# A change to a kernel

A Trainium2 kernel in raw Bass. Each change is traced through the code before it is run; then its result is given, and at the end why.

## The inputs

From the reference program:

~~~python
kernel_name = 'mk_conv_attn_hybrid_d4_conv_nchw1024_r4_160d8e'
~~~

The reference program's inputs, by name, type and shape:

~~~text
x: float32 [16, 256, 14, 14]
L0_conv_w1: float32 [64, 256, 1, 1]
L0_conv_b1: float32 [64]
L0_conv_g1: float32 [64]
L0_conv_be1: float32 [64]
L0_conv_w2: float32 [64, 64, 3, 3]
L0_conv_b2: float32 [64]
L0_conv_g2: float32 [64]
L0_conv_be2: float32 [64]
L0_conv_w3: float32 [256, 64, 1, 1]
L0_conv_b3: float32 [256]
L0_conv_g3: float32 [256]
L0_conv_be3: float32 [256]
L0_conv_residual_scale: float32 [1]
L1_conv_Wf: float32 [64, 256]
L1_conv_bf: float32 [64]
L1_conv_gf: float32 [64]
L1_conv_btf: float32 [64]
L1_conv_mf: float32 [64]
L1_conv_vf: float32 [64]
L1_conv_Wg: float32 [64, 256]
L1_conv_bg: float32 [64]
L1_conv_gg: float32 [64]
L1_conv_btg: float32 [64]
L1_conv_mg: float32 [64]
L1_conv_vg: float32 [64]
L1_conv_Wh: float32 [64, 256]
L1_conv_bh: float32 [64]
L1_conv_Wv: float32 [256, 64]
L1_conv_bv: float32 [256]
L2_attn_w_attn: float32 [256, 768]
L2_attn_b_attn: float32 [768]
L2_attn_w_proj: float32 [256, 256]
L2_attn_b_proj: float32 [256]
L2_ffn_norm_w: float32 [256]
L2_ffn_wq: float32 [256, 512]
L2_ffn_keys: float32 [8, 64, 2, 32]
L2_ffn_expert_down: float32 [4096, 256]
L2_ffn_expert_up: float32 [4096, 256]
L3_attn_Wq: float32 [256, 128]
L3_attn_Wk: float32 [256, 128]
L3_attn_Wv: float32 [256, 128]
L3_attn_Wout: float32 [128, 256]
L3_attn_bout: float32 [256]
L3_ffn_router_w: float32 [256, 8]
L3_ffn_w1: float32 [8, 256, 1024]
L3_ffn_b1: float32 [8, 1024]
L3_ffn_w2: float32 [8, 1024, 256]
L3_ffn_b2: float32 [8, 256]
~~~

## The kernel

This version passes the check below. Parts that the changes do not touch are left out, as marked.

~~~python
import concourse.bass as bass
from concourse import mybir
from contextlib import ExitStack
F32 = mybir.dt.float32
BF16 = mybir.dt.bfloat16
U32 = mybir.dt.uint32
ALU = mybir.AluOpType
ACT = mybir.ActivationFunctionType
LN_EXP = "natural_log_exp_and_others"
AX_X = mybir.AxisListType.X
LN_EPS, RMS_EPS = 1e-5, 1e-5
P = 128
B, C, HI, WI = 16, 256, 14, 14
HW = HI * WI
NT = B * HW
KC = C // P
TH = HW // 2
def wait(eng, semaphore, value):
    if isinstance(value, int) and value <= 0:
        return
    eng.wait_ge(semaphore, value)
# ... lines 22 to 28 left out
        self.eng, self.sem = eng, semaphore
        self.base, self.k, self.start, self.per = 0, 0, 0, None
    def turn(self, n, units=1):
        if isinstance(n, int) and n == 0:
            self.start, self.k = self.k, 0
            self.base = self.start
        else:
            if self.per is None:
                self.per = self.k
            assert self.k == self.per and self.per % units == 0
            self.base, self.k = self.start + n * (self.per // units), 0
    def step(self, ins):
        ins.then_inc(self.sem, 1)
        self.k += 1
    def wait(self, but=0):
        self.eng.wait_ge(self.sem, self.base + self.k - but)
# ... lines 45 to 55 left out
    def sb(self, name, shape, dt=F32):
        return self.ctx.enter_context(self.nc.sbuf_tensor(f"{self.name}_{name}", shape, dt))
    def ps(self, name, shape=(P, 512), dt=F32):
        return self.ctx.enter_context(self.nc.psum_tensor(f"{self.name}_{name}_ps", list(shape), dt))
    def sem(self, name):
        s = self.nc.alloc_semaphore(f"{self.name}_{name}")
        self.sems.append(s)
        return s
# ... lines 64 to 67 left out
def constants(nc, S):
    ident = S.sb("ident", [P, P])
    mean_w = S.sb("mean_w", [P, P])
    filled, done = S.sem("filled"), S.sem("ident_done")
    with nc.Block() as block:
        @block.gpsimd
        def _(pool):
# ... lines 75 to 77 left out
            nc.gpsimd.affine_select(out=ident[:, :], in_=ident[:, :], compare_op=ALU.not_equal, fill=1.0,
                                    base=0, pattern=[[-1, P]], channel_multiplier=1).then_inc(done, 1)
            pool.wait_ge(done, 2)
    return ident, mean_w
def layer_norm(nc, name, x, xn, mean_w, eps, norm_w=None, rms_eps=None, copy_dram=None):
    N = 392
    var_scale = 1.0 if norm_w is None else 1.0 + rms_eps
    with Scope(nc, name) as S:
# ... lines 86 to 134 left out
        def _(act):
            act.preload_act_table_set(LN_EXP)
            def body(i):
# ... lines 138 to 142 left out
                for p in range(2):
# ... lines 144 to 146 left out
                    nc.scalar.activation(lnv[p][:, :], var_ps[p][:, 0:N], ACT.Ln, scale=var_scale,
                                         bias=eps_col[:, 0:1]).then_inc(ln_ready, 1)
# ... lines 149 to 153 left out
        def _(dve):
# ... lines 155 to 169 left out
            def scale(n, p):
# ... lines 171 to 196 left out
def l0_conv(nc, x_dram, w, x, ident):
    MID = 64
# ... lines 199 to 210 left out
    with Scope(nc, "l0") as S:
# ... lines 212 to 236 left out
        scale, shift, off = S.sb("scale", [P, 4]), S.sb("shift", [P, 4]), S.sb("off", [P, 4])
# ... lines 238 to 250 left out
        LOW, HIGH = slice(0, MID), slice(MID, P)
# ... lines 252 to 273 left out
        def _(pool):
# ... lines 275 to 278 left out
            for d in (0, MID, -MID):
                pool.wait_ge(half_in, {0: 1, MID: 2, -MID: 3}[d])
                nc.gpsimd.affine_select(out=half_sum[:, :], in_=half_sum[:, :], compare_op=ALU.not_equal, fill=0.5,
                                        base=d, pattern=[[-1, P]], channel_multiplier=1).then_inc(half_in, 1)
# ... lines 283 to 345 left out
        def _(act):
# ... lines 347 to 356 left out
            for j, c in enumerate(ORDER):
                dst = padded_rows(c)[LOW, :, 1:1 + HI, 1:1 + WI]
# ... lines 359 to 457 left out
def l1_attention(nc, x, expert_in, out_rows, w, ident):
    MID = 64
    EPS = 1e-5
    SCALE = MID ** -0.5
    with Scope(nc, "l1") as S:
# ... lines 463 to 471 left out
        scale, shift, tmp = S.sb("scale", [MID, 2]), S.sb("shift", [MID, 2]), S.sb("tmp", [MID, 2])
# ... lines 473 to 487 left out
        w_in, consts, w_turned, w_ready = S.sem("w_in"), S.sem("consts"), S.sem("w_turned"), S.sem("w_ready")
# ... lines 489 to 531 left out
        def _(pe):
# ... lines 533 to 561 left out
            def turn(n, p):
                pe.wait_ge(pn_ready, n + 1)
                wait(pe, pt_ready, n - 1)
                for t in range(2):
                    for u in range(2):
                        mm = nc.tensor.transpose(pt_ps[p][0:TH, u * HW + t * TH:u * HW + (t + 1) * TH], pn[p][:, t, u * TH:(u + 1) * TH],
                                                 ident[0:TH, 0:TH])
                mm.then_inc(t_done, 1)
# ... lines 570 to 592 left out
        def _(act):
# ... lines 594 to 600 left out
            def inputs_out(n, p):
                act.wait_ge(fg_done, n + 1)
                wait(act, s_done, n - 1)
                for j in range(2):
                    ins = nc.scalar.activation(fg[p][:, j, :], a_ps[p][0:MID, j * HW:(j + 1) * HW], ACT.Relu,
                                               scale=scale[:, j:j + 1], bias=shift[:, j:j + 1])
# ... lines 607 to 615 left out
            def both(i, last):
                for p in range(2):
# ... lines 618 to 620 left out
                    for t in range(2):
                        ins = nc.scalar.activation(ex[p][:, t, :], s_ps[p][0:TH, t * HW:(t + 1) * HW], ACT.Exp, scale=SCALE,
                                                   bias=nm[p][:, t:t + 1], accum_out=total[p][:, t:t + 1])
# ... lines 624 to 678 left out
def attention(nc, name, x, mean_w, ident, heads, causal, q_scale, out_scale, load_w, w_out, b_qkv, b_out):
# ... lines 680 to 712 left out
    with Scope(nc, name) as S:
# ... lines 714 to 747 left out
        w_ready, b_done, b_ready = S.sem("w_ready"), S.sem("b_done"), S.sem("b_ready")
# ... lines 749 to 818 left out
        def _(pool):
# ... lines 820 to 832 left out
            def constants_in():
# ... lines 834 to 839 left out
                nc.gpsimd.affine_select(out=mask_s[:, :, :], in_=mask_s[:, :, :], compare_op=ALU.is_ge, fill=-1e30,
                                        base=0, pattern=[[0, 4], [-1, TH]], channel_multiplier=1).then_inc(consts, 1)
# ... lines 842 to 863 left out
        def _(pe):
# ... lines 865 to 957 left out
            for n in range(-LEAD_N, B + 1):
# ... lines 959 to 973 left out
                if n == 0:
                    pe.wait_ge(filled, 2 * NB)
                    if b_qkv is not None:
                        pe.wait_ge(b_ready, 1)
# ... lines 978 to 1004 left out
        def _(act):
# ... lines 1006 to 1010 left out
            def rstd_of(i):
                act.wait_ge(var_done, i + 1)
                nc.scalar.activation(lnv[:, :], ln_ps[:, 256:256 + HW], ACT.Ln, bias=eps_col[:, 0:1]).then_inc(ln_read, 1)
                act.wait_ge(ln_read, i + 1)
                wait(act, normed, i)
                nc.scalar.activation(rstd[:, :], lnv[:, :], ACT.Exp, scale=-0.5).then_inc(rstd_ready, 1)
            def projected(a, s):
                act.wait_ge((q_done, k_done)[s], a + 1)
                wait(act, cut[s], a)
                scale = (q_scale, 1.0)[s]
                if b_qkv is None:
                    nc.scalar.activation(full[s][:, :], io_ps[s][:, 0:MT * HW], ACT.Copy, scale=scale).then_inc(full_ready[s], 1)
                else:
                    for m in range(MT):
                        ins = nc.scalar.activation(full[s][:, m * HW:(m + 1) * HW], io_ps[s][:, m * HW:(m + 1) * HW], ACT.Identity,
                                                   scale=scale, bias=(bq, bk)[s][:, m:m + 1])
# ... lines 1027 to 1036 left out
            def inverse_sums(n, b):
# ... lines 1038 to 1043 left out
                nc.scalar.activation(rinv[e % 2][:, :], lns[:, :], ACT.Exp, scale=-1.0).then_inc(rinv_ready, 1)
# ... lines 1045 to 1055 left out
            ins.then_inc(w_ready, 1)
# ... lines 1057 to 1082 left out
        def _(dve):
            chain = Chain(dve, own)
            def centre(i):
                dve.wait_ge(mean_done, i + 1)
                wait(dve, v_done, i - 1)
                nc.vector.tensor_tensor(xn[i % 2][:, :, :], image(x, i), ln_ps[:, 0:HW].unsqueeze(1).broadcast_to([P, KC, HW]),
                                        ALU.subtract).then_inc(centred, 1)
            def scale(i):
                dve.wait_ge(rstd_ready, i + 1)
                nc.vector.tensor_tensor(xn[i % 2][:, :, :], xn[i % 2][:, :, :], rstd[:, :].unsqueeze(1).broadcast_to([P, KC, HW]),
                                        ALU.mult).then_inc(normed, 1)
# ... lines 1094 to 1100 left out
            def cut_rest(a, s):
# ... lines 1102 to 1104 left out
                nc.vector.tensor_tensor(pieces[s][:, 2, :], rest[s][:, :], pieces[s][:, 1, :], ALU.subtract).then_inc(cut[s], 1)
            def cut_max(n):
# ... lines 1107 to 1112 left out
                nc.vector.scalar_tensor_tensor(mrow[n % 2][:, 1, :], top, -1.0, mrow[n % 2][:, 0, :], ALU.mult, ALU.subtract).then_inc(m_cut, 1)
# ... lines 1114 to 1121 left out
            def normalize(n, b):
# ... lines 1123 to 1125 left out
                nc.vector.scalar_tensor_tensor(o[n % 2][:, b, :], o_ps[:, 0:HW], out_scale, rinv[e % 2][:, :], ALU.mult, ALU.mult).then_inc(o_ready, 1)
            def add_out(n):
                dve.wait_ge(proj_done, n + 1)
                for k in range(KC):
                    ins = nc.vector.scalar_tensor_tensor(image(x, n)[:, k, :], io_ps[1][:, k * HW:(k + 1) * HW], bo[:, k:k + 1],
                                                         image(x, n)[:, k, :], ALU.add, ALU.add)
                ins.then_inc(x_done, 1)
# ... lines 1133 to 1137 left out
            ins.then_inc(w_ready, 1)
            for n in range(-LEAD_N, B + 1):
                i_n, a, s = n + LEAD_N, n + LEAD_A, n + LEAD_S
                if n == -1:
                    dve.wait_ge(c_in, 16 * n_c)
                    if b_qkv is not None:
                        dve.wait_ge(b_done, 1)
                        nc.vector.scalar_tensor_tensor(bo[:, :], o_ps[:, 0:KC], out_scale, bo[:, :], ALU.mult, ALU.add).then_inc(b_ready, 1)
                        dve.wait_ge(b_ready, 1)
# ... lines 1147 to 1186 left out
def peer_ffn(nc, x, xn_dram, mean_w, w, ident):
    NH, NK, DK, TOP = 8, 64, 32, 16
    G16 = 2 * NH
    NP = NH * TOP
    TT = 128
    NTILE = 2
    CT = NTILE * TT
    NCHUNK = NT // CT
    HH, PP = NTILE * NH, NTILE * NP
    J = 32
    HT = TT // 2
    NHB = 2 * NTILE
    GT = HT // 4
    R = 4
# ... lines 1201 to 1205 left out
    with Scope(nc, "peer") as S:
# ... lines 1207 to 1209 left out
        oh_a = [S.sb(f"oh_a{p}", [P, HT, P], BF16) for p in range(2)]
        oh_h = [S.sb(f"oh_h{p}", [P, HT, J], BF16) for p in range(2)]
        oh_l = [S.sb(f"oh_l{p}", [P, HT, J], BF16) for p in range(2)]
# ... lines 1213 to 1222 left out
        starts_b, ranks_b = S.sb("starts_b", [TT, TOP, TOP], BF16), S.sb("ranks_b", [TT, TOP, TOP], BF16)
        flat = [oh_a[p][0:TT, :, :].rearrange("t r k -> t (r k)") for p in range(2)]
        sel = [flat[p][:, 0:TOP * PP].rearrange("t (a k) -> t a k", a=TOP) for p in range(2)]
        def behind(p, word, words, dt):
            o = TOP * PP + 2 * word
            return flat[p][:, o:o + 2 * words].bitcast(dt)
        t1, t2, t3 = (behind(0, i * PP, PP, F32) for i in range(3))
        bits, col = behind(0, 3 * PP, PP, U32), behind(0, 4 * PP, PP, U32)
        pos_b, col_b = behind(0, 5 * PP, PP // 2, BF16), behind(0, 5 * PP + PP // 2, PP // 2, BF16)
        f16 = behind(0, 6 * PP, PP, F32).rearrange("t (h a) -> t h a", a=TOP)
        p16 = behind(0, 7 * PP, PP, U32).rearrange("t (h a) -> t h a", a=TOP)
# ... lines 1234 to 1240 stand in the diff
        sim_ps = [S.ps(f"sim{p}") for p in range(2)]
        tr_ps, out_ps = S.ps("tr"), S.ps("out")
        w_in, d_in, w_turned = S.sem("w_in"), S.sem("d_in"), S.sem("w_turned")
# ... lines 1244 to 1257 stand in the diff
        xn = up[:, :, :].rearrange("p j d -> p (j d)")[:, 0:KC * NT].rearrange("p (k t) -> p k t", k=KC)
        room = dt[:, :, :, :].rearrange("p k j e -> p (k j e)")
        def spot(o, n=1):
            return room[:, o * N:(o + n) * N]
        sq = [spot(2 * p, 2).rearrange("p (k t) -> p k t", k=KC) for p in range(2)]
        xs, ss, lnv, rs = ([spot(4 + 2 * i + p) for p in range(2)] for i in range(4))
        eps_col, nw = room[:, 12 * N:12 * N + 1], room[:, 12 * N + 1:12 * N + 1 + KC]
        mean_ps, var_ps = x_ps[0:2], x_ps[2:4]
        summed, mean_ready, centred, squared = S.sem("summed"), S.sem("mean_ready"), S.sem("centred"), S.sem("squared")
        sq_summed, var_ready, ln_ready, rs_ready = S.sem("sq_summed"), S.sem("var_ready"), S.sem("ln_ready"), S.sem("rs_ready")
        normed, stored, nw_loaded, eps_set = S.sem("normed"), S.sem("stored"), S.sem("nw_loaded"), S.sem("eps_set")
# ... lines 1269 to 1275 stand in the diff
            return dram.rearrange("(i h j) d -> h i j d", h=2, j=J)[h]
        def chunks(eng, chunk):
            for p in range(2):
                chunk(p, p, CT, CT)
            with eng.Fori(1, NCHUNK // 2 - 1) as i:
                for p in range(2):
                    chunk(2 * i + p, p, CT, CT)
            for p in range(2):
                chunk(NCHUNK - 2 + p, p, CT, CT if p == 0 else REST)
            chunk(NCHUNK, 0, REST, 0)
        def tile_rows(tokens):
            return [min(TT, tokens - t0) for t0 in range(0, tokens, TT)]
        @block.sync
        def _(sp):
# ... lines 1290 to 1306 left out
            for p in range(2):
                sp.dma_start(xc[p][:, :, :], xn_dram[:, :, p * CT:(p + 1) * CT].rearrange("k p t -> p k t")).then_inc(xc_in[p], 16)
# ... lines 1309 to 1315 left out
            def body(i):
                for p in range(2):
                    n = 2 * i + p
                    sp.wait_ge(h_done, NPAIR * (n + 1))
                    sp.dma_start(xc[p][:, :, :], xn_dram[:, :, bass.ds((n + 2) * CT, CT)].rearrange("k p t -> p k t")).then_inc(xc_in[p], 16)
            steps(sp, NCHUNK // 2 - 1, body)
            sp.wait_ge(h_done, NPAIR * (NCHUNK - 1))
            sp.dma_start(xc[0][:, :, 0:REST], xn_dram[:, :, NCHUNK * CT:NT].rearrange("k p t -> p k t")).then_inc(xc_in[0], 16)
        @block.gpsimd
        def _(pool):
            nc.gpsimd.iota(iota_f[:, :], [[1, P]], base=0, channel_multiplier=0,
                           allow_small_or_imprecise_dtypes=True).then_inc(iota_done, 1)
            nc.gpsimd.iota(ranks_b[:, :, :], [[1, TOP], [0, TOP]], base=0, channel_multiplier=0,
                           allow_small_or_imprecise_dtypes=True).then_inc(iota_done, 1)
# ... lines 1330 to 1335 stand in the diff
                v = v16[:, :, :].rearrange("t (h w) a -> t w h a", w=2)
                o = 0
                for a0, na, nb in CAND:
                    out = cv[:, hs, o:o + na * nb]
                    v1, v2 = v[:, 0, hs, a0:a0 + na], v[:, 1, hs, 0:nb]
                    if na == 1:
                        v1 = v1.broadcast_to([TT, NH, nb])
                    elif nb == 1:
                        v2 = v2.broadcast_to([TT, NH, na])
                    else:
                        out = out.rearrange("t h (a b) -> t h a b", a=na)
                        v1 = v1.unsqueeze(3).broadcast_to([TT, NH, na, nb])
                        v2 = v2.unsqueeze(2).broadcast_to([TT, NH, na, nb])
                    nc.gpsimd.tensor_tensor(out, v1, v2, ALU.add).then_inc(cand_ready, 1)
                    o += na * nb
            def index_steps(n):
                nc.gpsimd.tensor_copy(i16f, i16[:, :, :]).then_inc(i16_copied, 1)
                pool.wait_ge(i16_copied, n + 1)
                for half in range(2):
                    entries = i16f.rearrange("t (h w) a -> t w a h", w=2)[:, half, :, :]
                    nc.gpsimd.tensor_tensor(step16[:, half, 1:TOP, :], entries[:, 1:TOP, :], entries[:, 0:TOP - 1, :],
                                            ALU.subtract).then_inc(steps_ready, 1)
                    nc.gpsimd.tensor_copy(step16[:, half, 0, :], entries[:, 0, :]).then_inc(steps_ready, 1)
            def weigh(n, jp, cols):
# ... lines 1360 to 1368 stand in the diff
                for jp in range(NPAIR):
                    weigh(n, jp, now)
                    if jp in tables:
# ... lines 1372 to 1377 stand in the diff
            def mean(n):
                pe.wait_ge(summed, n + 1)
                wait(pe, centred, n - 1)
                nc.tensor.matmul(mean_ps[n % 2][:, 0:N], mean_w[:, :], xs[n % 2], start=True, stop=True).then_inc(mean_ready, 1)
# ... lines 1382 to 1385 left out
            def queries(n, p, cols):
                if isinstance(n, int) and n == 0:
                    pe.wait_ge(normed, 1)
                    source = xn
                else:
# ... lines 1391 to 1396 stand in the diff
                                              source[:, k, 0:cols], start=(k == 0), stop=(k == KC - 1))
                mm.then_inc(q_done, 1)
            def scores(n, t, rows):
                pe.wait_ge(q_ready, n + 1)
                if t > 0:
                    pe.wait_ge(sim_ready, NTILE * n + t)
                for m in range(4):
                    mm = nc.tensor.matmul(sim_ps[m // 2][0:rows, (m % 2) * 4 * NK:(m % 2 + 1) * 4 * NK], qt[:, m, t * TT:t * TT + rows],
                                          keys_b[:, m, :], start=True, stop=True)
                mm.then_inc(sim_done, 1)
            def hidden(n, p, cols):
                for jp in range(NPAIR):
                    b = jp % 4
                    if jp < 4:
                        pe.wait_ge(m_copied, 4 * NHB * n + 4 * (cols // HT) - 3 + jp)
                    else:
                        pe.wait_ge(gelu_done, NPAIR * n + jp - 3)
                    for jj in range(2):
                        for k in range(KC):
# ... lines 1416 to 1430 stand in the diff
                    else:
                        pe.wait_ge(m_copied, 4 * NHB * n + 4 * (hb - 1) + q + 1)
                    for i in range(GT):
                        t = q * GT + i
                        nc.tensor.matmul(x_ps[q][:, i * J:(i + 1) * J], oh_a[hb % 2][:, t, :], oh_h[hb % 2][:, t, :], start=True, stop=False)
                        mm = nc.tensor.matmul(x_ps[q][:, i * J:(i + 1) * J], oh_a[hb % 2][:, t, :], oh_l[hb % 2][:, t, :], start=False, stop=True)
                    mm.then_inc(m_done, 1)
            def experts_out(n, cols, next_rows):
                wait(pe, x_done, n)
                for m in range(KC):
                    for j in range(J):
                        if m == 0 and j % 2 == 0:
# ... lines 1443 to 1452 stand in the diff
            mm.then_inc(w_turned, 1)
            for n in range(2):
                mean(n)
            for n in range(NLN):
# ... lines 1457 to 1459 left out
                if n == 1:
                    queries(0, 0, CT)
# ... lines 1462 to 1468 left out
            for s in range(J // JS):
                pe.wait_ge(d_in, 32 * (s + 1))
                for r in range(4):
# ... lines 1472 to 1474 left out
                    for jj in range(2):
                        for k in range(KC):
                            j = 2 * r + jj
                            mm = nc.tensor.transpose(x_ps[i % 4][:, (2 * jj + k) * P:(2 * jj + k + 1) * P],
                                                     stage[s % 2][:, j * C + k * P:j * C + (k + 1) * P], ident[:, :])
# ... lines 1480 to 1487 stand in the diff
                    scatter(n, hb)
                    if hb == 0 and then > 0:
                        queries(n + 1, 1 - p, then)
                    if 0 < hb <= len(next_rows):
                        scores(n + 1, hb - 1, next_rows[hb - 1])
                hidden(n, p, now)
                experts_out(n, now, next_rows)
            chunks(pe, chunk)
        @block.scalar
        def _(act):
# ... lines 1498 to 1502 left out
            def root(n):
                act.wait_ge(var_ready, n + 1)
                nc.scalar.activation(lnv[n % 2], var_ps[n % 2][:, 0:N], ACT.Ln, scale=1.0 + RMS_EPS, bias=eps_col).then_inc(ln_ready, 1)
                act.wait_ge(ln_ready, n + 1)
                wait(act, normed, n - 1)
                nc.scalar.activation(rs[n % 2], lnv[n % 2], ACT.Exp, scale=-0.5).then_inc(rs_ready, 1)
# ... lines 1509 to 1514 left out
            def score_out(n, t, rows):
                act.wait_ge(sim_done, NTILE * n + t + 1)
                for b in range(2):
                    ins = nc.scalar.activation(sc[t][0:rows, 8 * b:8 * b + 8, :], sim_ps[b][0:rows, :].rearrange("p (g k) -> p g k", g=8), ACT.Copy)
                ins.then_inc(sim_ready, 1)
# ... lines 1520 to 1532 left out
            for i in range(16):
                act.wait_ge(w_turned, i + 2)
                nc.scalar.activation(dt[:, :, 2 * i:2 * i + 2, :].rearrange("p k j e -> p j k e"),
                                     x_ps[i % 4][:, :].rearrange("p (j k e) -> p j k e", j=2, k=KC), ACT.Copy).then_inc(w_out, 1)
            def scattered(n, hb):
                for q in range(4):
                    act.wait_ge(m_done, 4 * NHB * n + 4 * hb + q + 1)
                    ts = slice(hb * HT + q * GT, hb * HT + (q + 1) * GT)
                    nc.scalar.activation(g[:, :, ts], x_ps[q][:, 0:GT * J].rearrange("p (t j) -> p j t", j=J), ACT.Copy).then_inc(m_copied, 1)
            def hidden_out(n, cols):
                for jp in range(NPAIR):
                    act.wait_ge(h_done, NPAIR * n + jp + 1)
# ... lines 1545 to 1573 stand in the diff
            def add_halves(n):
                wait(dve, mean_ready, n - 1)
                xt = tok(x, n)
                nc.vector.tensor_tensor(xs[n % 2], xt[:, 0, :], xt[:, 1, :], ALU.add).then_inc(summed, 1)
            def centre(n):
                dve.wait_ge(mean_ready, n + 1)
                nc.vector.tensor_tensor(tok(xn, n), tok(x, n), mean_ps[n % 2][:, 0:N].unsqueeze(1).broadcast_to([P, KC, N]),
                                        ALU.subtract).then_inc(centred, 1)
            def add_squares(n):
                dve.wait_ge(squared, n + 1)
                wait(dve, var_ready, n - 1)
                nc.vector.tensor_tensor(ss[n % 2], sq[n % 2][:, 0, :], sq[n % 2][:, 1, :], ALU.add).then_inc(sq_summed, 1)
            def scale(n):
# ... lines 1587 to 1596 left out
            for i in range(NLN // 2):
# ... lines 1598 to 1607 left out
                if i == 1:
                    dve.wait_ge(w_turned, 1)
                    dve.wait_ge(iota_done, TOP + 3)
# ... lines 1611 to 1661 left out
            def top_halves(n, t, rows):
                dve.wait_ge(sim_ready, NTILE * n + t + 1)
                nc.vector.memset(pad[:, 1 + t:2 + t], 0.0)
                groups = slice(t * G16, (t + 1) * G16)
                top16(v16[0:rows, groups, :], i16[0:rows, groups, :], [sc[t][0:rows, q, :] for q in range(G16)])
                chain.wait()
                nc.vector.memset(pad[:, 3 + t:4 + t], 0.0).then_inc(halves_done, 1)
            def make_codes(n, tiles):
                rows = tiles[0]
                chain.wait()
                wait(dve, m_done, 4 * NHB * n)
                for t in range(len(tiles)):
                    dve.wait_ge(cand_ready, len(CAND) * (NTILE * n + t + 1))
# ... lines 1675 to 1687 stand in the diff
                chain.step(nc.vector.tensor_scalar(t2, pos_b, 40.0, -4.0, ALU.is_ge, ALU.mult))
                chain.step(nc.vector.tensor_scalar(t3, pos_b, 56.0, -3.0, ALU.is_ge, ALU.mult))
                reached(0, pos_b, starts_b)
                chain.wait(but=1)
                chain.step(nc.vector.tensor_tensor(t1, t1, t2, ALU.add))
# ... lines 1693 to 1696 left out
                chain.step(nc.vector.scalar_tensor_tensor(bits, t1, 15.0, t3, ALU.add, ALU.add))
# ... lines 1698 to 1710 left out
                fold(0, 1, i1)
                chain.wait(but=1)
                times_steps(1)
                for size in (H, H // 2, H // 4, 1):
                    chain.wait()
                    fold(1, size, i2)
                chain.wait()
# ... lines 1718 to 1747 stand in the diff
                nc.vector.tensor_tensor(xs, xs, out_ps[:, 0:KC * CT].rearrange("p (k t) -> p k t", k=KC)[:, :, 0:cols], ALU.add).then_inc(x_done, 1)
            for t in range(NTILE):
                top_halves(0, t, TT)
            make_codes(0, tile_rows(CT))
            def chunk(n, p, now, then):
# ... lines 1753 to 1766 stand in the diff
                    make_codes(n + 1, tile_rows(then))
            chunks(dve, chunk)
            add_out(NCHUNK, REST)
def moe_ffn(nc, x, expert_in, out_rows, y_dram, mean_w, w, ident):
    E, F = 8, 1024
    CAP = NT // E
    NTILES = -(-NT // P)
# ... lines 1774 to 1782 left out
    with Scope(nc, "moe") as S:
# ... lines 1784 to 1788 left out
        rows = S.sb("rows", [P, NTILES, CW])
# ... lines 1790 to 1795 left out
        before = [S.sb(f"before{p}", [P, PAD + NTILES, E]) for p in range(2)]
        count, picked, base = S.sb("count", [P, NTILES, E]), S.sb("picked", [P, NTILES]), S.sb("base", [P, NTILES])
# ... lines 1798 to 1810 left out
        bank = [S.ps(f"b{q}") for q in range(8)]
# ... lines 1812 to 1820 left out
        scored, turned, own, var_ready = S.sem("scored"), S.sem("turned"), S.sem("own"), S.sem("var_ready")
# ... lines 1822 to 1874 left out
        def _(pool):
            nc.gpsimd.memset(ones[:, :], 1.0).then_inc(consts, 1)
            nc.gpsimd.iota(e_num[:, :, :], [[0, NTILES], [1, E]], base=0, channel_multiplier=0,
                           allow_small_or_imprecise_dtypes=True).then_inc(consts, 1)
            nc.gpsimd.iota(spare[:, :], [[P, NTILES]], base=NT, channel_multiplier=1,
                           allow_small_or_imprecise_dtypes=True).then_inc(consts, 1)
            nc.gpsimd.iota(vacant[:, :, :], [[CAP, E], [ST, 4]], base=NT + 1, channel_multiplier=1,
                           allow_small_or_imprecise_dtypes=True).then_inc(consts, 1)
# ... lines 1883 to 1885 left out
            nc.gpsimd.affine_select(out=tri[:, :], in_=ones[:, :], compare_op=ALU.is_ge, fill=0.0,
                                    base=0, pattern=[[1, P]], channel_multiplier=-1).then_inc(consts, 1)
# ... lines 1888 to 1901 left out
        def _(pe):
# ... lines 1903 to 1907 left out
            nc.tensor.transpose(bank[5][:, E * KF:E * KF + E * KC], b2_rows[:, :], ident[0:E * KC, 0:E * KC]).then_inc(b1_turned, 1)
            for g in range(NG):
# ... lines 1910 to 1914 left out
                for j in group(g):
# ... lines 1916 to 1918 left out
                    mm.then_inc(turned, 1)
# ... lines 1920 to 1986 left out
        def _(act):
# ... lines 1988 to 1990 left out
            nc.scalar.activation(b2[:, :], bank[5][:, E * KF:E * KF + E * KC], ACT.Copy).then_inc(b1_ready, 1)
            for g in range(NG):
# ... lines 1993 to 1995 left out
                nc.scalar.activation(lnv[:, a:b], mv[:, a:b, 1], ACT.Ln, bias=eps_col[:, 0:1]).then_inc(ln_ready, 1)
                act.wait_ge(ln_ready, g + 1)
                nc.scalar.activation(rs[:, a:b], lnv[:, a:b], ACT.Exp, scale=-0.5).then_inc(rs_ready, 1)
# ... lines 1999 to 2010 left out
            def experts(i, last):
                for p in range(2):
                    e = 2 * i + p
                    wait(act, y_done, KC * (e - 1))
                    for f in range(KF):
                        act.wait_ge(h_done, KF * e + f + 1)
                        nc.scalar.activation(h[p][:, f, :], a_ps[f % 4][:, 0:CAP], ACT.Relu, bias=b1[:, bass.ds(e * KF + f, 1)]).then_inc(h_ready, 1)
# ... lines 2018 to 2025 left out
        def _(dve):
# ... lines 2027 to 2033 left out
            nc.vector.tensor_tensor(centred[:, :, :], router[:, :, :], col_mean[:, :].unsqueeze(1).broadcast_to([P, KC, E]),
                                    ALU.subtract).then_inc(router_ready, 1)
# ... lines 2036 to 2038 left out
            def spread(g):
                js = group(g)
                for j in js:
                    dve.wait_ge(turned, min(j // 2 * 2 + 2, NTILES))
                    chain.step(nc.vector.bn_stats(stats[:, j, :], row_ps(j)))
                chain.wait()
                for j in js:
                    ins = nc.vector.bn_aggr(mv[:, j, :], stats[:, j:j + 1, :])
                ins.then_inc(var_ready, 1)
# ... lines 2048 to 2140 left out
def network(nc, w, y_dram):
    with Scope(nc, "net") as S:
        ident, mean_w = constants(nc, S)
# ... lines 2144 to 2174 left out
~~~

## The check

Each version is built for the chip and then run in the instruction-level simulator with its race detector on. The run must end, and the outputs must be finite and agree with the reference within bounds. A version can fail by a data race, a semaphore race, a deadlock, NaN or inf, wrong values, a read of memory that it has not written, or a refusal by the build. The simulator fills memory that was never written with NaN and refuses most reads of bytes that still belong to an earlier tile. The race detector takes semaphore waits and drains, with what follows from them, as order. Queue order serves between TensorE's matmuls and transposes, except in the row-tile case below; on another engine it does not order a compute instruction's write after an earlier compute instruction's read, whatever the distance. It also counts as data races, when nothing orders them, two engines on one PSUM bank and 32-partition quadrant, reads included; two matmuls from different row tiles of one tiling mode into one bank and quadrant; and two Pool instructions in which different Q7 cores both read or both write the same 16 partitions, the cores being counted from each operand's start partition. A wait on an engine's compute instruction covers its earlier compute instructions. Most reads of SBUF or PSUM bytes last written under another tensor's name are refused, padding included.

## Change 1, to the kernel above

~~~diff
--- before.py
+++ after.py
@@ -1234,7 +1234,9 @@
         i16f = behind(1, 0, 2 * PP, F32).rearrange("t (g a) -> t g a", a=TOP)
         step16 = behind(1, 2 * PP, PP, BF16).rearrange("t (w a h) -> t w a h", w=2, a=TOP)
         i1, i2 = t2, t3
-        codes = behind(1, 3 * PP, 3 * PP, F32).rearrange("t (s k) -> t s k", s=3)
+        codes = behind(1, 3 * PP, 2 * PP, F32).rearrange("t (s k) -> t s k", s=2)
+        w_all, w_high, w_low = (behind(1, (5 + i) * PP, PP, F32) for i in range(3))
+        w_rounded = behind(1, 7 * PP, PP // 2, BF16)
         a_t, b_t = S.sb("a_t", [P, CT, R], BF16), S.sb("b_t", [P, CT, R], BF16)
         wh_t, wl_t = S.sb("wh_t", [P, CT, R], BF16), S.sb("wl_t", [P, CT, R], BF16)
         x_ps = [S.ps(f"x{p}") for p in range(4)]
@@ -1244,14 +1246,19 @@
         w_out = S.sem("w_out")
         xc_in = [S.sem(f"xc_in{p}") for p in range(2)]
         q_done, q_ready, sim_done, sim_ready = S.sem("q_done"), S.sem("q_ready"), S.sem("sim_done"), S.sem("sim_ready")
-        codes_ready, tr_done, tr_ready, wl_ready = S.sem("codes_ready"), S.sem("tr_done"), S.sem("tr_ready"), S.sem("wl_ready")
+        codes_ready, tr_done, a_ready, b_ready = S.sem("codes_ready"), S.sem("tr_done"), S.sem("a_ready"), S.sem("b_ready")
+        found, rounded, w_split, low_made, w_tr_done, w_ready = (
+            S.sem(name) for name in ("found", "rounded", "w_split", "low_made", "w_tr_done", "w_ready"))
         oh_ready, h_done, gelu_done, m_done, g_done = S.sem("oh_ready"), S.sem("h_done"), S.sem("gelu_done"), S.sem("m_done"), S.sem("g_done")
         m_copied = S.sem("m_copied")
         halves_done, cand_ready = S.sem("halves_done"), S.sem("cand_ready")
         i16_copied, steps_ready = S.sem("i16_copied"), S.sem("steps_ready")
         out_done, x_done, own, keys_ready = S.sem("out_done"), S.sem("x_done"), S.sem("own"), S.sem("keys_ready")
         iota_done = S.sem("iota_done")
-        pad = S.sb("pad", [1, 1 + 3 * NTILE])
+        ACOLS = 24
+        col_bias = S.sb("col_bias", [P, ACOLS + 1])
+        side_ready, abs_done = S.sem("side_ready"), S.sem("abs_done")
+        pad = S.sb("pad", [1, 2 + 3 * NTILE])
         block = S.block()
         N = 392
         NLN = NT // N
@@ -1269,7 +1276,7 @@
         def tok(t, n):
             return t[:, :, n * N:(n + 1) * N]
         NPAIR = J // 2
-        TURN_AT = J // 2
+        WEIGHTS_AT, TURN_AT = (0, J - 1), (1, J // 2 - 1)
         JS = 8
         stage = [g[:, 0:10, :].rearrange("p j t -> p (j t)")[:, 0:JS * C], g[:, 10:20, :].rearrange("p j t -> p (j t)")[:, 0:JS * C]]
         def by_halves(dram, h):
@@ -1330,6 +1337,9 @@
             for a in range(TOP):
                 nc.gpsimd.memset(starts_b[:, a, :], float(row_start[a])).then_inc(iota_done, 1)
             nc.gpsimd.memset(keys_b[:, :, :], 0.0).then_inc(iota_done, 1)
+            nc.gpsimd.iota(col_bias[:, 0:ACOLS], [[-1, ACOLS]], base=ACOLS - P, channel_multiplier=0,
+                           allow_small_or_imprecise_dtypes=True).then_inc(iota_done, 1)
+            nc.gpsimd.memset(col_bias[:, ACOLS:ACOLS + 1], 1.0).then_inc(iota_done, 1)
             def candidates(n, t):
                 pool.wait_ge(halves_done, NTILE * n + t + 1)
                 hs = slice(t * NH, (t + 1) * NH)
@@ -1360,9 +1370,13 @@
                 pool.wait_ge(gelu_done, NPAIR * n + jp + 1)
                 pair = g[:, 2 * jp:2 * jp + 2, 0:cols]
                 nc.gpsimd.tensor_tensor(pair, pair, act_out[jp % 2][:, :, 0:cols], ALU.mult).then_inc(g_done, 1)
+            def low_parts(n):
+                pool.wait_ge(w_split, n + 1)
+                nc.gpsimd.tensor_tensor(w_low, w_all, w_high, ALU.subtract).then_inc(low_made, 1)
             for t in range(NTILE):
                 candidates(0, t)
             index_steps(0)
+            low_parts(0)
             def chunk(n, p, now, then):
                 tables = dict(zip((5, 11), range(len(tile_rows(then)))))
                 pool.wait_ge(m_copied, 4 * NHB * n + 4 * (now // HT))
@@ -1372,6 +1386,7 @@
                         candidates(n + 1, tables[jp])
                 if then > 0:
                     index_steps(n + 1)
+                    low_parts(n + 1)
             chunks(pool, chunk)
         @block.tensor
         def _(pe):
@@ -1391,6 +1406,7 @@
                     pe.wait_ge(xc_in[p], 8 * (n - p) + 16)
                     source = xc[p]
                 wait(pe, sim_ready, NTILE * n)
+                wait(pe, w_ready, n)
                 for m in range(4):
                     for k in range(KC):
                         mm = nc.tensor.matmul(sim_ps[m // 2][:, (m % 2) * CT:(m % 2) * CT + cols], wq[:, k, m * P:(m + 1) * P],
@@ -1416,15 +1432,24 @@
                             mm = nc.tensor.matmul(x_ps[b][:, jj * CT:jj * CT + cols], dt[:, k, 2 * jp + jj, :], xc[p][:, k, 0:cols],
                                                   start=(k == 0), stop=(k == KC - 1))
                     mm.then_inc(h_done, 1)
-            def turn(n, t, rows):
-                pe.wait_ge(codes_ready, n + 1)
-                wait(pe, tr_ready, NTILE * n + t)
-                wait(pe, wl_ready, NTILE * n + t)
-                for s in range(3):
-                    mm = nc.tensor.transpose(tr_ps[:, s * TT:s * TT + rows], codes[0:rows, s, t * NP:(t + 1) * NP], ident[0:rows, 0:rows])
-                mm.then_inc(tr_done, 1)
+            def turn_weights(n, tiles):
+                pe.wait_ge(low_made, n + 1)
+                pe.wait_ge(sim_ready, NTILE * n + len(tiles))
+                for s, source in enumerate((w_high, w_low)):
+                    for t, rows in enumerate(tiles):
+                        mm = nc.tensor.transpose(sim_ps[0][:, (s * NTILE + t) * TT:(s * NTILE + t) * TT + rows],
+                                                 source[0:rows, t * NP:(t + 1) * NP], ident[0:rows, 0:rows])
+                mm.then_inc(w_tr_done, 1)
+            def turn(n, tiles):
+                wait(pe, a_ready, NTILE * n)
+                for t, rows in enumerate(tiles):
+                    for s in (1, 0):
+                        pe.wait_ge(codes_ready, 2 * n + 2 - s)
+                        nc.tensor.transpose(tr_ps[:, (2 * t + s) * TT:(2 * t + s) * TT + rows],
+                                            codes[0:rows, s, t * NP:(t + 1) * NP], ident[0:rows, 0:rows]).then_inc(tr_done, 1)
             def scatter(n, hb):
                 pe.wait_ge(oh_ready, NHB * n + hb + 1)
+                pe.wait_ge(side_ready, NHB * n + hb + 1)
                 for q in range(4):
                     if hb == 0:
                         wait(pe, gelu_done, NPAIR * n - 3 + q)
@@ -1443,10 +1468,12 @@
                             pe.wait_ge(g_done, NPAIR * n + j // 2 + 1)
                         mm = nc.tensor.matmul(out_ps[:, m * CT:m * CT + cols], up[:, j, m * P:(m + 1) * P], g[:, j, 0:cols],
                                               start=(j == 0), stop=(j == J - 1))
-                        if m == KC - 1 and j == TURN_AT:
-                            for t, rows in enumerate(next_rows):
-                                turn(n + 1, t, rows)
-                mm.then_inc(out_done, 1)
+                        if m == KC - 1 and j == J - 1:
+                            mm.then_inc(out_done, 1)
+                        if (m, j) == WEIGHTS_AT and next_rows:
+                            turn_weights(n + 1, next_rows)
+                        if (m, j) == TURN_AT and next_rows:
+                            turn(n + 1, next_rows)
             pe.wait_ge(w_in, 16 * 2)
             for m in range(4):
                 mm = nc.tensor.transpose(tr_ps[:, m * NK:(m + 1) * NK], keys_n[:, m * P:(m + 1) * P], ident[0:NK, 0:NK])
@@ -1480,8 +1507,8 @@
                     mm.then_inc(w_turned, 1)
             pe.wait_ge(w_out, 16)
             pe.wait_ge(w_in, 16 * 4)
-            for t in range(NTILE):
-                turn(0, t, TT)
+            turn_weights(0, [TT] * NTILE)
+            turn(0, [TT] * NTILE)
             def chunk(n, p, now, then):
                 next_rows = tile_rows(then)
                 for hb in range(now // HT):
@@ -1545,29 +1572,59 @@
                     wait(act, g_done, NPAIR * n + jp - 1)
                     nc.scalar.activation(act_out[jp % 2][:, :, 0:cols], x_ps[jp % 4][:, 0:2 * CT].rearrange("p (j t) -> p j t", j=2)[:, :, 0:cols],
                                          ACT.Gelu).then_inc(gelu_done, 1)
-            def turned(n, t, rows):
-                act.wait_ge(tr_done, NTILE * n + t + 1)
-                ts = slice(t * TT, t * TT + rows)
-                if t == 0:
-                    wait(act, oh_ready, NHB * n)
-                for dst, c in ((wh_t, 2), (a_t, 0), (b_t, 1)):
-                    ins = nc.scalar.activation(dst[:, ts, :], tr_ps[:, c * TT:c * TT + rows].unsqueeze(2).broadcast_to([P, rows, R]), ACT.Copy)
-                ins.then_inc(tr_ready, 1)
-            for t in range(NTILE):
-                turned(0, t, TT)
+            def side_columns(n, hb):
+                q = hb % 2
+                wait(act, m_done, 16 * n + 4 * (hb - 1))
+                ts = slice(hb * HT, (hb + 1) * HT)
+                for k in range(ACOLS):
+                    ins = nc.scalar.activation(oh_a[q][:, :, P - ACOLS + k], a_t[:, ts, 0], ACT.Abs, bias=col_bias[:, k:k + 1])
+                ins.then_inc(abs_done, 1)
+                act.wait_ge(abs_done, NHB * n + hb + 1)
+                side = oh_a[q][:, :, P - ACOLS:P]
+                nc.scalar.activation(side, side, ACT.Relu, scale=-1.0, bias=col_bias[:, ACOLS:ACOLS + 1]).then_inc(side_ready, 1)
+            def split_weights(n):
+                act.wait_ge(found, n + 1)
+                fv = f16.rearrange("t h k -> t (h k)")
+                nc.scalar.activation(w_rounded, fv, ACT.Relu).then_inc(rounded, 1)
+                nc.scalar.activation(w_all, fv, ACT.Relu)
+                act.wait_ge(rounded, n + 1)
+                nc.scalar.activation(w_high, w_rounded, ACT.Copy).then_inc(w_split, 1)
+            def weights_out(n, cols):
+                act.wait_ge(w_tr_done, n + 1)
+                wait(act, oh_ready, NHB * n)
+                for s, dst in enumerate((wh_t, wl_t)):
+                    ins = nc.scalar.activation(dst[:, 0:cols, :], sim_ps[0][:, s * CT:s * CT + cols].unsqueeze(2).broadcast_to([P, cols, R]), ACT.Copy)
+                ins.then_inc(w_ready, 1)
+            def turned(n, tiles):
+                for t, rows in enumerate(tiles):
+                    ts = slice(t * TT, t * TT + rows)
+                    for i, (dst, c, ready) in enumerate(((b_t, 1, b_ready), (a_t, 0, a_ready))):
+                        act.wait_ge(tr_done, 2 * NTILE * n + 2 * t + i + 1)
+                        nc.scalar.activation(dst[:, ts, :], tr_ps[:, (2 * t + c) * TT:(2 * t + c) * TT + rows].unsqueeze(2).broadcast_to([P, rows, R]),
+                                             ACT.Copy).then_inc(ready, 1)
+            split_weights(0)
+            weights_out(0, CT)
+            turned(0, [TT] * NTILE)
             def chunk(n, p, now, then):
                 next_rows = tile_rows(then)
+                n_hb = now // HT
+                for hb in range(min(2, n_hb)):
+                    side_columns(n, hb)
                 wait(act, out_done, n)
-                for hb in range(now // HT):
+                for hb in range(n_hb):
                     scattered(n, hb)
                     if hb == 0 and then > 0:
                         wait(act, g_done, NPAIR * n)
                         query_out(n + 1, then)
                     if 0 < hb <= len(next_rows):
                         score_out(n + 1, hb - 1, next_rows[hb - 1])
+                    if hb + 2 < n_hb:
+                        side_columns(n, hb + 2)
                 hidden_out(n, now)
-                for t, rows in enumerate(next_rows):
-                    turned(n + 1, t, rows)
+                if then > 0:
+                    split_weights(n + 1)
+                    weights_out(n + 1, then)
+                turned(n + 1, next_rows)
             chunks(act, chunk)
         @block.vector
         def _(dve):
@@ -1675,13 +1732,12 @@
                     nc.vector.memset(pad[:, 5 + t:6 + t], 0.0)
                     hs = slice(t * NH, (t + 1) * NH)
                     top16(f16[0:rows, hs, :], p16[0:rows, hs, :], [cv[0:rows, h, :] for h in range(t * NH, (t + 1) * NH)])
-                fv = f16.rearrange("t h k -> t (h k)")
                 pv = p16.rearrange("t h k -> t k h")
                 def by_rank(m):
                     return m.rearrange("t (k h) -> t k h", h=HH)
                 chain.wait()
-                wait(dve, tr_done, NTILE * n)
-                chain.step(nc.vector.tensor_scalar(codes[:, 2, :], fv, 0.0, None, ALU.max))
+                nc.vector.memset(pad[:, 7:8], 0.0).then_inc(found, 1)
+                wait(dve, tr_done, 2 * NTILE * n)
                 chain.step(nc.vector.tensor_copy(by_rank(pos_b), pv))
                 chain.wait()
                 chain.step(nc.vector.tensor_scalar(t1, pos_b, 16.0, -8.0, ALU.is_ge, ALU.mult))
@@ -1718,30 +1774,28 @@
                 chain.step(nc.vector.tensor_scalar(t1, i2, 32.0, 64.0, ALU.is_ge, ALU.mult))
                 chain.wait()
                 row, column = (codes[:, c, :].rearrange("t (h k) -> t k h", k=TOP) for c in range(2))
-                nc.vector.tensor_tensor(row, by_rank(t1), by_rank(i1), ALU.add)
                 nc.vector.scalar_tensor_tensor(column, by_rank(t1), -0.5, by_rank(i2), ALU.mult, ALU.add).then_inc(codes_ready, 1)
-            def low_weights(n, t, rows):
-                dve.wait_ge(tr_ready, NTILE * n + t + 1)
-                ts = slice(t * TT, t * TT + rows)
-                nc.vector.tensor_tensor(wl_t[:, ts, :], tr_ps[:, 2 * TT:2 * TT + rows].unsqueeze(2).broadcast_to([P, rows, R]),
-                                        wh_t[:, ts, :], ALU.subtract).then_inc(wl_ready, 1)
+                nc.vector.tensor_tensor(row, by_rank(t1), by_rank(i1), ALU.add).then_inc(codes_ready, 1)
             def one_hots(n, hb):
                 q = hb % 2
                 wait(dve, m_done, 16 * n + 4 * (hb - 1))
-                if hb % 2 == 0:
-                    dve.wait_ge(wl_ready, NTILE * n + hb // 2 + 1)
                 ts = slice(hb * HT, (hb + 1) * HT)
                 def spread(v, columns):
                     return v[:, ts, :].unsqueeze(2).broadcast_to([P, HT, columns // R, R])
                 def number(columns):
                     return iota_f[:, 0:columns].rearrange("p (r s) -> p r s", s=R).unsqueeze(1).broadcast_to([P, HT, columns // R, R])
-                def view(m):
-                    return m[:, :, :].rearrange("p t (r s) -> p t r s", s=R)
-                nc.vector.tensor_tensor(view(oh_a[q]), spread(a_t, P), number(P), ALU.is_equal)
-                chain.step(nc.vector.tensor_tensor(view(oh_l[q]), spread(b_t, J), number(J), ALU.is_equal))
+                def view(m, columns):
+                    return m[:, :, 0:columns].rearrange("p t (r s) -> p t r s", s=R)
+                if hb % 2 == 0:
+                    dve.wait_ge(b_ready, NTILE * n + hb // 2 + 1)
+                chain.step(nc.vector.tensor_tensor(view(oh_l[q], J), spread(b_t, J), number(J), ALU.is_equal))
+                if hb % 2 == 0:
+                    dve.wait_ge(a_ready, NTILE * n + hb // 2 + 1)
+                nc.vector.tensor_tensor(view(oh_a[q], P - ACOLS), spread(a_t, P - ACOLS), number(P - ACOLS), ALU.is_equal)
+                dve.wait_ge(w_ready, n + 1)
                 chain.wait()
-                nc.vector.tensor_tensor(view(oh_h[q]), view(oh_l[q]), spread(wh_t, J), ALU.mult)
-                nc.vector.tensor_tensor(view(oh_l[q]), view(oh_l[q]), spread(wl_t, J), ALU.mult).then_inc(oh_ready, 1)
+                nc.vector.tensor_tensor(view(oh_h[q], J), view(oh_l[q], J), spread(wh_t, J), ALU.mult)
+                nc.vector.tensor_tensor(view(oh_l[q], J), view(oh_l[q], J), spread(wl_t, J), ALU.mult).then_inc(oh_ready, 1)
             def add_out(n, cols):
                 dve.wait_ge(out_done, n + 1)
                 xs = x[:, :, bass.ds(n * CT, cols)]
@@ -1753,14 +1807,12 @@
                 if p == 0 and now == CT:
                     chain.turn(n, 2)
                 tiles, n_hb = tile_rows(now), now // HT
-                low_weights(n, 0, tiles[0])
-                one_hots(n, 0)
-                if len(tiles) > 1:
-                    low_weights(n, 1, tiles[1])
-                if not (isinstance(n, int) and n == 0):
-                    add_out(n - 1, CT)
-                for hb in range(1, n_hb):
+                for hb in range(n_hb):
+                    if hb == 1:
+                        dve.wait_ge(tr_done, 2 * NTILE * n + 2 * len(tiles))
                     one_hots(n, hb)
+                    if hb == min(2, n_hb - 1) and not (isinstance(n, int) and n == 0):
+                        add_out(n - 1, CT)
                 if then > 0:
                     for t, rows in enumerate(tile_rows(then)):
                         top_halves(n + 1, t, rows)
~~~

### Trace

1. The hunks, in order.
 - Views: `codes` shrinks to 2 planes. `w_all`, `w_high`, `w_low` and `w_rounded` are new views in `oh_a[1]`.
 - Semaphores: `tr_ready` and `wl_ready` go. `a_ready`, `b_ready`, `found`, `rounded`, `w_split`, `low_made`, `w_tr_done`, `w_ready`, `side_ready` and `abs_done` come. `col_bias` is [128, 25]; `pad` grows to 8.
 - Schedule: `WEIGHTS_AT = (0, 31)`, `TURN_AT = (1, 15)`.
 - Pool: an iota and a memset into `col_bias`, plus `low_parts`.
 - PE: `queries` waits on `w_ready`. `turn_weights` writes `sim_ps[0]`. `turn` writes four column blocks of `tr_ps`. `scatter` waits on `side_ready`.
 - ACT: `side_columns`, `split_weights`, `weights_out`, and `turned` split per code.
 - DVE: `found`, codes in swapped order, `low_weights` removed, `one_hots` limited to 104 columns, `add_out` moved to hb 2.

2. Views. PP = 256, and `flat[p]` has 64*128 = 8192 bf16 elements. `behind` starts at 4096, so 2048 words = 8*PP are available. `codes` takes 3PP to 5PP, `w_all` 5PP, `w_high` 6PP, `w_low` 7PP and `w_rounded` 7PP to 7.5PP. Does `w_low` destroy `w_rounded`? Pool writes `w_low` after `pool.wait_ge(w_split, n + 1)`, and `w_split` is incremented by the very read of `w_rounded`. That closes. The new SBUF is about 100 bytes per partition plus 4, and `pad[:, 7:8]` fits 8 columns.

3. `col_bias`. Column k holds -104-k and column 24 holds 1.0, so relu(1 - |a - (104+k)|) is the one-hot of columns 104 to 127. The values are right. ACT has no printed wait on `iota_done`; is the read ordered? Pool writes `col_bias` before `low_parts(0)`, which increments `low_made`. PE waits on that, then increments `w_tr_done`, on which ACT waits in `weights_out(0, CT)`. A wait on Pool's instruction covers its earlier ones, so this closes. DVE's `TOP + 3` = 19 still counts 2 iotas, 16 memsets and `keys_b`; the two new increments are 20 and 21.

4. Weight path. DVE finishes `f16`, `chain.wait()` passes, and `found` rises. ACT writes `w_rounded` and `w_all`, waits on `rounded`, and writes `w_high`. Pool subtracts after `w_split`, which covers `w_all`. PE waits for `low_made >= n+1` and `sim_ready`. The blocks in `sim_ps[0]` start at (2s+t)*128, at most 384+128 = 512 columns, one bank. `weights_out` reads from s*256, which matches for 256 and for 64 tokens. The next `queries(n+1)` waits for `w_ready >= n+1`, the count after chunk n's weights. That bank is safe: each side waits for all of the other's work.

5. Aliases of `oh_a`. `side_columns(n, hb)` waits for `m_done` 16n+4(hb-1), the end of the previous use of the same half. For hb 0 and 1 it also follows `turned`, whose last wait needs 4n+2*len(tiles) increments of `tr_done`, hence both `codes_ready` increments and all DVE work before them. DVE writes `oh_a[1]` at hb 1 only after `tr_done` reaches the full count, so PE's reads of `codes` are over. ACT's reads of `f16` are covered by `w_split`, then `low_made`, then `w_tr_done`.

6. Cycles. ACT fills sides 0 and 1, then side hb+2 after `scattered(n, hb)`, whose m_done wait of 16n+4hb+4 equals what `side_columns` needs. PE at (0, 31) waits on `low_made`, which needs `found`, which needs DVE past chunk n's one-hots and `add_out(n-1)`. The latter needs only `out_done` n, already incremented by the previous `experts_out`. For the last full chunk `next_rows` is [64], and for the REST chunk it is empty. No cycle appears.

7. `tr_ps`. The writer is
`nc.tensor.transpose(tr_ps[:, (2 * t + s) * TT:...` with `.then_inc(tr_done, 1)` on each transpose. The reader waits `act.wait_ge(tr_done, 2 * NTILE * n + 2 * t + i + 1)`.
 First trip, n=0: PE has no `a_ready` wait. T1 (t=0, s=1) writes columns 128:256 and gives `tr_done` 1. T2 (t=0, s=0) waits `codes_ready` 2 and writes columns 0:128, giving 2. T3 writes 384:512, giving 3. T4 writes 256:384, giving 4.
 ACT passes `tr_done >= 1` and reads columns 128:256 into `b_t`. The columns are disjoint from those of T2, T3 and T4. Does disjointness suffice? All four blocks lie in one 2 KiB bank, 512 fp32 columns, and both engines cover the quadrants. The Trainium skill's page "PSUM — Partial Sum Buffer" states that a collision goes by bank and quadrant, whatever the columns, and the check counts it as a data race.

8. Does anything order T2 against ACT's first read? T2's wait is `codes_ready` 2, from DVE, whose `row` instruction waits on nothing from that read. T3 and T4 wait on the same `codes_ready` values, already met. The removed version had `wait(pe, tr_ready, NTILE * n + t)`, holding tile 1 until ACT had read tile 0, and ACT read only after all three transposes of a tile. The new `wait(pe, a_ready, NTILE * n)` stands once, before the tile loop, and covers only the previous chunk. In the other direction, `tr_done >= 1` covers T1 alone.

9. A middle trip, n=5: PE waits `a_ready` 10, T1 gives `tr_done` 21, ACT reads at 21, and T2, T3 and T4 follow without a wait on ACT. At n=12 there is one tile: T1 gives 49, T2 gives 50, and the read at 49 is still unordered with T2. The pair is open in every chunk. Timing could spread the accesses, since ACT may still be in `weights_out`, but no semaphore says so.

10. Another new access: `side_columns(0, 0)` reads `a_t[:, ts, 0]`, which ACT itself wrote in `turned`. For n=0, hb=0 its `m_done` wait is skipped and ACT never waits on `a_ready`. The `b_t` and `a_t` writes of tile 1 lie between. Whether the detector objects to this read after write on one engine at that distance is not settled here, but any objection would be of the same class.

11. DVE remainder. `oh_l` is stepped on `chain`, and `chain.wait()` precedes its use. `wh_t` and `wl_t` come after `w_ready >= n+1`. One chain step in `make_codes` is removed in every chunk alike, so `turn` stays consistent. Swapping `column` and `row` agrees with `2 * n + 2 - s`.

12. Weighing. Values, space and liveness close. The unordered pair on bank `tr_ps`, PE's T2 to T4 against ACT's read of T1's block, is present from the first `turn(0, ...)` and has no ordering wait either way. Step 10 is a weaker candidate of the same kind. The forecast is a data race reported on the PSUM bank of `tr_ps`.

Verdict before the run: it fails with a data race (chance of passing: 12 in 100).

### Result

The version failed with a data race.

~~~text
PsumBankConflict: PSUM bank conflict (core 0): Activation READ(peer_tr_ps) and the earlier PE WRITE(peer_tr_ps) both use PSUM bank 6, partitions 0-31, and nothing orders them: the earlier instruction is PE instruction #3043 and engine Activation is only synchronized with PE instructions through #3040.
Prior Instruction I-7953 :  PE Matmult wait:S[peer_codes_ready]>=2 out=[dt.float32@peer_tr_ps_set+256:[[512, 128], [1, 128]]] in=[dt.float32@net_ident_set:[[128, 128], [1, 128]], dt.float32@peer_oh_a1_set+2944:[[4096, 128], [1, 128]]] start_tensor_calc=True stop_tensor_calc=True is_transpose=True tile_size=(128, 128) tile_position=(0, 0)  update:S[peer_tr_done]++1
Current Instruction I-12887 : ACT Activation wait:S[peer_tr_done]>=1 out=[dt.bfloat16@peer_b_t_set:[[1024, 128], [1, 512]]] in=[dt.float32@peer_tr_ps_set+128:[[512, 128], [1, 128], [0, 4]], 0, 1, 0] func=ActivationFunctionType.Copy  update:S[peer_b_ready]++1
~~~

## Trying a fix

Steps 7 to 9 found it. I-7953 is T4, the write at `tr_ps+256`; I-12887 is ACT's first read, at +128, after `tr_done` 1. ACT must await the tile set's last transpose. Step 10's same-engine read of `a_t` needs `a_ready` too.

~~~diff
--- before.py
+++ after.py
@@ -1576,4 +1576,5 @@
                 q = hb % 2
                 wait(act, m_done, 16 * n + 4 * (hb - 1))
+                act.wait_ge(a_ready, NTILE * n + hb // 2 + 1)
                 ts = slice(hb * HT, (hb + 1) * HT)
                 for k in range(ACOLS):
@@ -1599,6 +1600,6 @@
                 for t, rows in enumerate(tiles):
                     ts = slice(t * TT, t * TT + rows)
-                    for i, (dst, c, ready) in enumerate(((b_t, 1, b_ready), (a_t, 0, a_ready))):
-                        act.wait_ge(tr_done, 2 * NTILE * n + 2 * t + i + 1)
+                    act.wait_ge(tr_done, 2 * NTILE * n + 2 * len(tiles))
+                    for dst, c, ready in ((b_t, 1, b_ready), (a_t, 0, a_ready)):
                         nc.scalar.activation(dst[:, ts, :], tr_ps[:, (2 * t + c) * TT:(2 * t + c) * TT + rows].unsqueeze(2).broadcast_to([P, rows, R]),
                                              ACT.Copy).then_inc(ready, 1)
~~~

ACT now starts reading the bank after four transposes, or two for the 64-token chunk, and PE's `a_ready` wait guards the next writes. The wait sits inside the tile loop, so the empty list after the last chunk waits for nothing. No transpose needs an ACT read of its own chunk, so no cycle appears. The `a_ready` counts match those in `one_hots`. The remaining risk is a later fault in `side_columns` or in left-out lines. Chance of passing: 85 in 100.

The patched version passed the check.

The patched version passed, so the run confirms the fix as a whole; on a chip it was not run. The patch cures the fault: ACT reads `tr_ps` after the chunk's last transpose into that one bank. It gives up copying the first column codes while later transposes run. The `a_ready` hunk was not tested alone. "No transpose needs an ACT read of its own chunk" holds only for reads of `tr_ps`: `turn_weights`, which PE issues before `turn`, waits on `low_made`, which follows ACT's read of the same chunk's `f16`.

## Why change 1 failed

The deciding rule is the check's, and the Trainium skill's PSUM page agrees: bank and quadrant decide, not addresses. Before the change one `tr_done` increment stood for all three transposes of a tile, and PE waited on `tr_ready` and `wl_ready` before the next tile.

On a chip the failing order permits real overlap. The same page reports an error status and mostly wrong data for colliding readers. This kernel on a chip: not run.

The trace in hindsight. The forecast was right. Steps 7 and 8 decided it, and both hold.

Step 10 left the missing wait before the read of `a_t` open. The message does not settle it; the patched version does not have the gap. The step looked only at n=0; at n=12, with one tile, the `a_t` write comes directly before the read. Whether the detector would object was not run.

To carry over. When one semaphore increment per group of PSUM writes is split into one per write, check that every write to that bank and quadrant, whatever its columns, is ordered with the read: either the reader's count covers the write, or the write waits for the read.
